# Moving the expert-weight split into the attention phase, spreading the first pair's layernorm and gate fills over separate PSUM banks, and re-timing the layernorm/gate steps against the expert products

A Trainium2 kernel in raw Bass, reviewed for correctness before it was run.

## The reference

~~~python
import numpy as np
import jax
import jax.numpy as jnp
def _softmax(x, axis=-1):
    return jax.nn.softmax(x, axis=axis)
def _gelu(x):
    return jax.nn.gelu(x, approximate=True)
def _silu(x):
    return jax.nn.silu(x)
def _sigmoid(x):
    return jax.nn.sigmoid(x)
def _layernorm(x, axis=-1, eps=1e-05):
    m = jnp.mean(x, axis=axis, keepdims=True)
    v = jnp.var(x, axis=axis, keepdims=True)
    return (x - m) / jnp.sqrt(v + eps)
def _scatter_add(tgt, idx, src, axis=0):
    return tgt.at[idx].add(src)
def _segment_sum(src, seg, n):
    return jax.ops.segment_sum(src, seg, n)
kernel_name = 'mk_early_fusion_d1_tok_img256_r4_fdeaf4'
def setup_inputs(seed: int=0):
    np.random.seed(seed)
    _w = jnp.asarray
    def _rec_inputs():
        import jax
        import jax.numpy as jnp
        _rk = jax.random.key(seed)
        x = -7.10856e-05 + 0.999911 * jax.random.normal(jax.random.fold_in(_rk, 1), (8, 64, 128, 64), jnp.float32)
        txt = -0.000161634 + 0.479995 * jax.random.normal(jax.random.fold_in(_rk, 2), (8, 32, 64), jnp.float32)
        return (x, txt)
    x, txt = _rec_inputs()
    def _L0_tok_setup():
        import jax, jax.numpy as jnp
        import numpy as np
        PATCH_LEN = 16
        STRIDE = 8
        PAD = 8
        key = jax.random.key(seed)
        k1, k2 = jax.random.split(key)
        x = jax.random.normal(k1, (32, 64, 128, 64), dtype=jnp.float32)
        in_feat = 64 * (PATCH_LEN // 2 + 1) * 2
        W = jax.random.normal(k2, (64, in_feat), dtype=jnp.float32) * 0.02
        return {'x': x, 'W': W}
    _L0_tok_all = _L0_tok_setup()
    _L0_tok_in = {k: v for k, v in _L0_tok_all.items() if k in ('W',)}
    del _L0_tok_all
    def _L0_attn_setup():
        import jax, jax.numpy as jnp
        import numpy as np
        DIM = 64
        NUM_HEADS = 4
        HEAD_DIM = DIM // NUM_HEADS
        SCALE = HEAD_DIM ** (-0.5)
        key = jax.random.key(seed)
        k1, k2, k3, k4 = jax.random.split(key, 4)
        B, N, C = (2, 1024, DIM)
        x = jax.random.normal(k1, (B, N, C), dtype=jnp.float32)
        w_qkv = jax.random.normal(k2, (3 * C, C), dtype=jnp.float32) * C ** (-0.5)
        w_proj = jax.random.normal(k3, (C, C), dtype=jnp.float32) * C ** (-0.5)
        b_proj = jax.random.normal(k4, (C,), dtype=jnp.float32) * 0.02
        return {'x': x, 'w_qkv': w_qkv, 'w_proj': w_proj, 'b_proj': b_proj}
    _L0_attn_all = _L0_attn_setup()
    _L0_attn_in = {k: v for k, v in _L0_attn_all.items() if k in ('w_qkv', 'w_proj', 'b_proj')}
    del _L0_attn_all
    def _L0_ffn_setup():
        import jax, jax.numpy as jnp
        import numpy as np
        B, T, D, H, E = (16, 1024, 64, 128, 8)
        key = jax.random.key(seed)
        ks = jax.random.split(key, 5)
        x = jax.random.normal(ks[0], (B, T, D), dtype=jnp.float32)
        gate_w = jax.random.normal(ks[1], (D, E), dtype=jnp.float32) * 0.02
        gate_b = jnp.zeros((E,), dtype=jnp.float32)
        W1 = jax.random.normal(ks[2], (E, D, H), dtype=jnp.float32) * 0.02
        b1 = jnp.zeros((E, H), dtype=jnp.float32)
        W2 = jax.random.normal(ks[3], (E, H, D), dtype=jnp.float32) * 0.02
        b2 = jnp.zeros((E, D), dtype=jnp.float32)
        return {'x': x, 'gate_w': gate_w, 'gate_b': gate_b, 'W1': W1, 'b1': b1, 'W2': W2, 'b2': b2}
    _L0_ffn_all = _L0_ffn_setup()
    _L0_ffn_in = {k: v for k, v in _L0_ffn_all.items() if k in ('gate_w', 'gate_b', 'W1', 'b1', 'W2', 'b2')}
    del _L0_ffn_all
    return {'x': x, 'txt': txt, 'L0_tok_W': _L0_tok_in['W'], 'L0_attn_w_qkv': _L0_attn_in['w_qkv'], 'L0_attn_w_proj': _L0_attn_in['w_proj'], 'L0_attn_b_proj': _L0_attn_in['b_proj'], 'L0_ffn_gate_w': _L0_ffn_in['gate_w'], 'L0_ffn_gate_b': _L0_ffn_in['gate_b'], 'L0_ffn_W1': _L0_ffn_in['W1'], 'L0_ffn_b1': _L0_ffn_in['b1'], 'L0_ffn_W2': _L0_ffn_in['W2'], 'L0_ffn_b2': _L0_ffn_in['b2']}
def reference(x, txt, L0_tok_W, L0_attn_w_qkv, L0_attn_w_proj, L0_attn_b_proj, L0_ffn_gate_w, L0_ffn_gate_b, L0_ffn_W1, L0_ffn_b1, L0_ffn_W2, L0_ffn_b2):
    import jax
    import jax.numpy as jnp
    def _L0_tok_ref(x, W):
        import jax, jax.numpy as jnp
        import numpy as np
        PATCH_LEN = 16
        STRIDE = 8
        PAD = 8
        B, C, T, V = x.shape
        xp = jnp.pad(x, ((0, 0), (0, 0), (0, PAD), (0, 0)), mode='edge')
        Tp = T + PAD
        N = (Tp - PATCH_LEN) // STRIDE + 1
        idx = jnp.arange(N)[:, None] * STRIDE + jnp.arange(PATCH_LEN)[None, :]
        patches = xp[:, :, idx, :]
        patches = jnp.transpose(patches, (0, 4, 2, 3, 1))
        xf = jnp.fft.rfft(patches, axis=-2, norm='ortho')
        F = xf.shape[-2]
        x_real = xf.real.reshape(B, V, N, F * C)
        x_imag = xf.imag.reshape(B, V, N, F * C)
        x_emb = jnp.concatenate([x_real, x_imag], axis=-1)
        x_emb = x_emb @ W.T
        return x_emb.reshape(B, V * N, -1)
    def _L0_attn_ref(x, w_qkv, w_proj, b_proj):
        import jax, jax.numpy as jnp
        import numpy as np
        DIM = 64
        NUM_HEADS = 4
        HEAD_DIM = DIM // NUM_HEADS
        SCALE = HEAD_DIM ** (-0.5)
        B, N, C = x.shape
        H, D = (NUM_HEADS, HEAD_DIM)
        qkv = x @ w_qkv.T
        qkv = qkv.reshape(B, N, 3, H, D).transpose(2, 0, 3, 1, 4)
        q, k, v = (qkv[0], qkv[1], qkv[2])
        attn = jnp.einsum('bhnd,bhmd->bhnm', q, k) * SCALE
        attn = jax.nn.softmax(attn, axis=-1)
        out = jnp.einsum('bhnm,bhmd->bhnd', attn, v)
        out = out.transpose(0, 2, 1, 3).reshape(B, N, C)
        out = out @ w_proj.T + b_proj
        return out
    def _L0_ffn_ref(x, gate_w, gate_b, W1, b1, W2, b2):
        import jax, jax.numpy as jnp
        import numpy as np
        B, T, D, H, E = (16, 1024, 64, 128, 8)
        Bb, Tt, Dd = x.shape
        Ee = gate_w.shape[1]
        xf = x.reshape(-1, Dd)
        N = xf.shape[0]
        logits = xf @ gate_w + gate_b
        probs = jax.nn.softmax(logits, axis=-1)
        top2_vals, top2_idx = jax.lax.top_k(probs, 2)
        cw = jnp.zeros((N, Ee), dtype=xf.dtype).at[jnp.arange(N)[:, None], top2_idx].add(top2_vals)
        def step(acc, params):
            w1, bb1, w2, bb2, we = params
            h = jax.nn.gelu(xf @ w1 + bb1, approximate=False)
            y = h @ w2 + bb2
            return (acc + we[:, None] * y, None)
        out, _ = jax.lax.scan(step, jnp.zeros_like(xf), (W1, b1, W2, b2, cw.T))
        return out.reshape(Bb, Tt, Dd)
    h = _L0_tok_ref(x, L0_tok_W)
    h = jnp.concatenate([h, txt], axis=1)
    h = h + _L0_attn_ref(_layernorm(h, axis=-1), L0_attn_w_qkv, L0_attn_w_proj, L0_attn_b_proj)
    h = h + _L0_ffn_ref(_layernorm(h, axis=-1), L0_ffn_gate_w, L0_ffn_gate_b, L0_ffn_W1, L0_ffn_b1, L0_ffn_W2, L0_ffn_b2)
    return h
_drawn_inputs = setup_inputs
def setup_inputs(seed=0):
    import zlib
    import numpy as np
    out = dict(_drawn_inputs(seed))
    spreads = {'L0_ffn_gate_b': (0.0, 0.1), 'L0_ffn_b1': (0.0, 0.8), 'L0_ffn_b2': (0.0, 0.1)}
    factors = {'L0_ffn_W1': 7.059, 'L0_ffn_W2': 6.027}
    for name, (base, spread) in spreads.items():
        noise = np.random.default_rng([zlib.crc32(name.encode()), seed]).standard_normal(out[name].shape)
        drawn = base * np.exp(spread * noise) if base else spread * noise
        out[name] = jnp.asarray(drawn.astype(out[name].dtype))
    for name, factor in factors.items():
        out[name] = (out[name] * factor).astype(out[name].dtype)
    return out
~~~

## The kernel before

This version passed the check below.

Parts that the change does not touch are left out, as marked.

~~~python
from contextlib import ExitStack
import concourse.bass as bass
from concourse import mybir
F32 = mybir.dt.float32
BF16 = mybir.dt.bfloat16
ALU = mybir.AluOpType
ACT = mybir.ActivationFunctionType
AX = mybir.AxisListType
P = 128
B, C, T, V = 8, 64, 128, 64
TXT = 32
D = 64
PATCH, STRIDE = 16, 8
NPATCH = T // STRIDE
NFREQ = PATCH // 2 + 1
IMG = V * NPATCH
L = IMG + TXT
H, DH = 4, 16
E, HID = 8, 128
PAIRS = B // 2
CH = L // 3
NCH = 3
QTP = IMG // P + 1
LP = QTP * P
KT = IMG // P
HALF = IMG // 2
SCALE = float(DH) ** -0.5
EPS = 1e-5
ROWS = 6 * DH
UNITS = NCH * (1 + KT * H)
GROUPS = NCH * KT
QT = H * KT
MAXU = 2 * QT + 2 + NCH
PARTS = [(0, 0), (0, 1), (1, 0), (0, 2), (1, 1), (2, 0)]
C_ID, C_CENTRE, C_MEAN, C_DEN, C_FOLD, C_DFT, C_ORDER, C_TAIL = 0, 128, 256, 384, 512, 576, 592, 600
C_COLS = 632
AT_VALUES = [0, 3]
AT_RECIP = 5
AT_FINISH = [14, 17, 20, 23, 26, 29]
AT_TOKENISE = [42, 47, 50, 53, 56, 59, 62, 65, 68]
AT_REFINE = 80
FIRST_MAX = 14
AT_SHIFT = FIRST_MAX + 71
AT_PROJECT = [90, 93, 96]
PV_LAG = 2 * H
N_SETUP = 11
SHIFT_DMAS = 3
N_FFN = 8
PRESETS = 20
USES = {"tokenise": 9, "project": 3, "values": 2, "shift": 1, "finish": 6}
def build(nc, x, txt, tok_w, w_qkv, w_proj, b_proj, gate_w, gate_b, w1, b1, w2, b2, consts, out):
    with ExitStack() as ctx:
        def sb(name, shape, dt=F32):
            return ctx.enter_context(nc.sbuf_tensor(name, shape, dt))
        def bank(name):
            return ctx.enter_context(nc.psum_tensor(name, [P, 512], F32))
        def sem(name):
            return ctx.enter_context(nc.semaphore(name))
        cw_dram = nc.dram_tensor("gates_by_expert", [E, B * L], F32, kind="Internal").ap()
# ... lines 60 to 66 left out
        v_in = sb("v_in", [D, 2, D])
        proj_in = sb("proj_in", [D, H, 32])
        qkT = sb("qkT", [P, P])
        vT = sb("vT", [P, 2, D])
        projT = sb("projT", [P, D])
        proj_bias = sb("proj_bias", [P, 1])
        gate_sb = sb("gate_sb", [P, E])
        gate_bias = sb("gate_bias", [P, E])
        w1_sb = sb("w1_sb", [P, E, HID])
        w2_sb = sb("w2_sb", [P, E, D])
        biases = sb("biases", [P, E + E // 2])
        b1_sb, b2_sb = biases[:, 0:E], biases[:, E:E + E // 2]
        bias_in = sb("bias_in", [E + E // 2, P])
        tok_m = sb("tok_m", [P, 8, D])
        h2_all = sb("h2_all", [P, PAIRS, L])
        banks = [bank(f"bank{i}") for i in range(8)]
        score_bank = banks[0:3]
        o_bank = banks[3]
        max_bank = banks[4:7]
# ... lines 86 to 93 left out
        side_free = sem("side_free")
        rstd_act = sem("rstd_act")
        rstd_dve = sem("rstd_dve")
        xn_ready = sem("xn_ready")
        h_copied = sem("h_copied")
        h_stored = sem("h_stored")
        part1_done = sem("part1_done")
        part2_done = sem("part2_done")
        part3_done = sem("part3_done")
        stacked = sem("stacked")
        v_ready = sem("v_ready")
        max_scores = sem("max_scores")
        max_done = sem("max_done")
        neg_max = sem("neg_max")
        shift_step = sem("shift_step")
        shifted = sem("shifted")
        scores_ready = sem("scores_ready")
        exp_done = sem("exp_done")
        pv_done = sem("pv_done")
# ... lines 113 to 119 left out
        def sb1(name, shape, dt=F32):
            return phase1.enter_context(nc.sbuf_tensor(name, shape, dt))
# ... lines 122 to 191 left out
        NEXT = ("values", "maxima", "shift")
        BESIDE = {0: NEXT + ("project", "tokenise"), "odd": NEXT + ("load", "project", "finish"),
                  "even": NEXT + ("project", "finish", "tokenise"), 5: NEXT + ("project", "finish"),
                  6: NEXT + ("finish",), 7: ("finish",)}
        def run_phase1(eng, attend_unit, side, after_slot):
            def slot(b, par, q, g, stages):
                for u in range(UNITS):
# ... lines 199 to 231 left out
            for i in range(USES["finish"]):
                side("finish", i, 7, 1, 3, g7 + USES["finish"])
        def at_least(eng, s, value):
            if not isinstance(value, int) or value > 0:
                eng.wait_ge(s, value)
        def full(eng, i, g):
            eng.wait_ge(side_full, g + i + 1)
            return side_bank
        def freed(eng, i, g):
            at_least(eng, side_free, g + i + 1)
        X_DMAS = 9
        chunk = [slice(c * CH, (c + 1) * CH) for c in range(NCH)]
        def guess_rstd(act, var, rstd, rstd_sq, n, done):
# ... lines 245 to 247 left out
            act.wait_ge(done, 3 * n + 2)
            nc.scalar.activation(rstd_sq[:, :], rstd[:, :], ACT.Square).then_inc(done, 1)
        def refine_rstd(dve, var, rstd, rstd_sq, c, n, guessed, done):
            dve.wait_ge(guessed, 3 * n + 3)
# ... lines 252 to 254 left out
            nc.vector.scalar_tensor_tensor(out=rstd[:, chunk[c]], in0=rstd_sq[:, chunk[c]], scalar=1.5,
                                           in1=rstd[:, chunk[c]], op0=ALU.add, op1=ALU.mult).then_inc(done, 1)
        with nc.Block() as block:
            @block.sync
            def _(sp):
                def load_x(pair):
                    for bp in range(2):
                        src = x[bass.ds(2 * pair + bp, 1)].rearrange("o c t v -> (o c) t v")
                        for th in range(2):
# ... lines 264 to 267 left out
                            sp.dma_start(xt[bp][part, NPATCH, :, :],
                                         src[:, T - 1:T, :].broadcast_to([C, 4, V])).then_inc(x_loaded, 16)
                    sp.dma_start(text_in[:, :, :], txt[bass.ds(2 * pair, 2)].rearrange("b t d -> t b d"))\
                      .then_inc(x_loaded, 16)
# ... lines 272 to 286 left out
                for half in range(2):
                    rows = slice(D * half, D * half + D)
                    sp.dma_start(proj_bias[rows, :], b_proj.rearrange("(n o) -> n o", o=1)).then_inc(ffn_loaded, 16)
                    sp.dma_start(gate_sb[rows, :], gate_w).then_inc(ffn_loaded, 16)
                    sp.dma_start(w1_sb[rows, :, :], w1.rearrange("e c n -> c e n")).then_inc(ffn_loaded, 16)
                sp.dma_start(gate_bias[:, :], gate_b.rearrange("(o e) -> o e", o=1).broadcast_to([P, E]))\
                  .then_inc(ffn_loaded, 16)
# ... lines 294 to 302 left out
                def side(stage, i, t, par, pair, g):
# ... lines 304 to 332 left out
                    elif stage == "finish" and i == 5 and par == 1:
# ... lines 334 to 337 left out
                        if not (isinstance(t, int) and t == B - 1):
                            sp.wait_ge(xn_ready, pair + 2)
                            sp.dma_start(h_res[:, :], h_new[:, :]).then_inc(h_copied, 16)
                run_phase1(nc.sync, attend_unit, side, lambda b, par: None)
                sp.wait_ge(ffn_loaded, 16 * N_FFN)
            @block.gpsimd
            def _(pool):
                def side(stage, i, t, par, pair, g):
                    if stage == "refine":
                        for c in range(NCH):
                            pool.wait_ge(rstd_dve, 2 * (NCH * pair + c + 1))
                            last = nc.gpsimd.tensor_tensor(xn[:, chunk[c]], xc[:, chunk[c]], rstd[:, chunk[c]], ALU.mult)
                        last.then_inc(xn_ready, 1)
                    elif stage == "project":
                        pool.wait_ge(part2_done, NCH * t + i + 1)
                        at_least(pool, stacked, 16 * 12 * t)
                        nc.gpsimd.tensor_tensor(qk_part[2][:, chunk[i]], qk_rest[:, chunk[i]], qk_part[1][:, chunk[i]],
                                                ALU.subtract).then_inc(part3_done, 1)
                    elif stage == "finish" and i % 2 == 0:
                        freed(pool, i, g)
# ... lines 358 to 362 left out
            def _(act):
# ... lines 364 to 369 left out
                nc.scalar.activation(biases[:, :], banks[0][:, 2 * P:2 * P + E + E // 2], ACT.Copy)
                nc.scalar.activation(projT[:, :], banks[0][:, P + D:P + 2 * D], ACT.Copy).then_inc(setup_done, 1)
                def evacuate_o(b, par, qc):
                    act.wait_ge(o_ready, NCH * b + qc + 1)
                    nc.scalar.activation(ot[par][:, chunk[qc]], o_bank[:, 0:CH], ACT.Copy).then_inc(o_free, 1)
                def attend_unit(b, par, u, g):
                    qc, r = divmod(u, 1 + KT * H)
                    act.wait_ge(scores_ready, UNITS * b + u + 1)
                    src = score_bank[u % 3][:, 0:CH]
                    if r == 0:
                        nc.scalar.activation(probs_tail[qc][:, :], src, ACT.Exp, scale=SCALE).then_inc(exp_done, 1)
                        return
                    kt, h = divmod(r - 1, H)
                    group = KT * qc + kt
                    if h == 0:
                        at_least(act, pv_done, GROUPS * b + group - 2)
                    nc.scalar.activation(probs[:, group % 3, h, :], src, ACT.Exp, scale=SCALE).then_inc(exp_done, 1)
                    if r == 6 and qc > 0:
                        evacuate_o(b, par, qc - 1)
                def side(stage, i, t, par, pair, g):
                    if stage == "project":
                        bank = full(act, i, g)
                        at_least(act, stacked, 16 * 12 * t)
                        nc.scalar.activation(qk_part[0][:, chunk[i]], bank[:, 0:CH], ACT.Copy).then_inc(part1_done, 1)
                    elif stage == "values":
                        bank = full(act, i, g)
# ... lines 396 to 404 left out
                    elif stage == "tokenise" and i in (0, 2):
                        bank = full(act, i, g)
                        at_least(act, h_copied, 16 * pair)
                        cols, n = (slice(0, HALF), HALF) if i == 0 else (slice(IMG, L), TXT)
                        nc.scalar.activation(h_new[:, cols], bank[:, 0:n], ACT.Copy).then_inc(side_free, 1)
                    elif stage == "tokenise" and 3 <= i < 6:
                        c = i - 3
                        bank = full(act, i, g)
                        nc.scalar.activation(xc[:, chunk[c]], bank[:, 0:CH], ACT.Copy)
                        nc.scalar.activation(sq[:, chunk[c]], bank[:, 0:CH], ACT.Square).then_inc(side_free, 1)
                    elif stage == "finish" and i % 2 == 0:
                        bank = full(act, i, g)
                        nc.scalar.activation(recip[:, chunk[i // 2]], bank[:, 0:CH], ACT.Copy).then_inc(side_free, 1)
                    elif stage == "tokenise" and i == 8:
                        freed(act, 8, g)
# ... lines 420 to 422 left out
            def _(dve):
# ... lines 424 to 438 left out
                nc.vector.tensor_copy(tok_m[:, :, :].rearrange("p k d -> p d k"),
                                      banks[1][:, :].rearrange("p (d k) -> p d k", k=8)).then_inc(setup_done, 1)
                def side(stage, i, t, par, pair, g):
                    if stage == "recip":
                        dve.wait_ge(den_moved, 16 * (t + 1))
# ... lines 444 to 473 left out
                    elif stage == "shift":
                        bank = full(dve, 0, g)
                        at_least(dve, shifted, 16 * SHIFT_DMAS * t)
                        src = bank[0:H * QTP, 0:P]
                        nc.vector.tensor_copy(m_part[:, 0, :], src).then_inc(shift_step, 1)
                        dve.wait_ge(shift_step, 3 * t + 1)
                        nc.vector.tensor_tensor(m_rest[:, :], src, m_part[:, 0, :], ALU.subtract)\
# ... lines 481 to 486 left out
                    elif stage == "project":
# ... lines 488 to 490 left out
                        nc.vector.tensor_tensor(qk_rest[:, chunk[i]], side_bank[:, 0:CH], qk_part[0][:, chunk[i]],
                                                ALU.subtract).then_inc(side_free, 1)
                        freed(dve, i, g)
                        nc.vector.tensor_copy(qk_part[1][:, chunk[i]], qk_rest[:, chunk[i]]).then_inc(part2_done, 1)
# ... lines 495 to 498 left out
                    elif stage == "tokenise" and i >= 6:
                        c = i - 6
                        bank = full(dve, i, g)
                        nc.vector.tensor_scalar(var[:, chunk[c]], bank[:, 0:CH], EPS, None, ALU.add).then_inc(side_free, 1)
                    elif stage == "finish":
                        c = i // 2
                        if i % 2 == 1:
                            bank = full(dve, i, g)
                            rows = slice(D * par, D * par + D)
                            dve.wait_ge(h_copied, 16 * (pair + 1))
                            dve.wait_ge(ffn_loaded, 16 * N_FFN)
                            nc.vector.scalar_tensor_tensor(out=h_res[rows, chunk[c]], in0=bank[rows, 0:CH],
                                                           scalar=proj_bias[rows, :], in1=h_res[rows, chunk[c]],
                                                           op0=ALU.add, op1=ALU.add).then_inc(side_free, 1)
                run_phase1(nc.vector, lambda b, par, u, g: None, side, lambda b, par: None)
            @block.tensor
            def _(pe):
                pe.wait_ge(setup_loaded, 16 * N_SETUP)
                nc.tensor.transpose(banks[0][:, 0:P], qkv_in[:, :, :].rearrange("p a c -> p (a c)"), ident)
                nc.tensor.transpose(banks[0][:, P:P + D], v_in[:, :, :].rearrange("p a c -> p (a c)"), ident[0:D, 0:D])
                nc.tensor.transpose(banks[0][:, P + D:P + 2 * D], proj_in[:, :, :].rearrange("p h d -> p (h d)"),
                                    ident[0:D, 0:D])
                nc.tensor.transpose(banks[0][:, 2 * P:2 * P + E + E // 2], bias_in[:, :],
                                    ident[0:E + E // 2, 0:E + E // 2]).then_inc(setup_psum, 1)
# ... lines 523 to 530 left out
                def heads_times_v(b, par, group, g):
                    qc, kt = divmod(group, KT)
                    pe.wait_ge(exp_done, UNITS * b + (1 + KT * H) * qc + 1 + H * kt + H)
                    if kt == 0:
                        at_least(pe, o_free, NCH * b + qc)
# ... lines 536 to 542 left out
                    if kt == KT - 1:
                        nc.tensor.matmul(o_bank[:, 0:CH], v_tail[par][:, :], probs_tail[qc][:, :], start=False, stop=True,
                                         skip_group_check=True).then_inc(o_ready, 1)
                def attend_unit(b, par, u, g):
                    qc, r = divmod(u, 1 + KT * H)
                    if u == 0:
# ... lines 549 to 563 left out
                def embed(half, part):
# ... lines 565 to 571 left out
                    return last
                def side(stage, i, t, par, pair, g):
                    rows = None if par is None else slice(D * par, D * par + D)
                    if stage == "maxima":
# ... lines 576 to 615 left out
                    elif stage == "project":
                        if i == 0:
                            pe.wait_ge(xn_ready, pair + 1)
                        last = nc.tensor.matmul(bank[:, 0:CH], qkT[rows, :], xn[rows, chunk[i]], start=True, stop=True)
                    elif stage == "values":
# ... lines 621 to 651 left out
        TILES = 2 * KT + 2
# ... lines 653 to 655 left out
        rest = sb("rest", [P, TILES, E])
        hit = sb("hit", [P, TILES, E])
        first_hot = sb("first_hot", [P, TILES, E])
        top = sb("top", [P, TILES, 1])
        total = sb("total", [P, TILES, 1])
        cw_t = sb("cw_t", [P, P])
        cw_tail = sb("cw_tail", [2 * E, TXT])
        x01 = sb("x01", [P, B, L], BF16)
        x02 = sb("x02", [P, B, L], BF16)
        w01, w10, w20 = [sb(name, [P, E, HID], BF16) for name in ("w01", "w10", "w20")]
        y2, xc2, sq2, var2 = sb("y2", [P, L]), sb("xc2", [P, L]), sb("sq2", [P, L]), sb("var2", [P, L])
        rstd2, rstd2_sq = sb("rstd2", [P, L]), sb("rstd2_sq", [P, L])
        x_part = [sb(f"x_part{i}", [P, L], BF16) for i in range(3)]
        x_rest = sq2
        cwb = [sb(f"cwb{i}", [P, E // 2, L]) for i in range(2)]
        h2 = [sb(f"h2_{i}", [D, L]) for i in range(2)]
        hid = sb("hid", [P, 4, CH])
        prod = sb("prod", [P, 4, CH])
        acc = sb("acc", [P, 2, L])
        outs = [sb(f"outs{i}", [P, KT, D]) for i in range(2)]
        out_tail = [sb(f"out_tail{i}", [TXT, D]) for i in range(2)]
        norm_full = sem("norm_full")
        norm_read = sem("norm_read")
        rstd2_act = sem("rstd2_act")
        rstd2_dve = sem("rstd2_dve")
        y2_ready = sem("y2_ready")
        x_part0 = sem("x_part0")
        x_split = sem("x_split")
        x_stacked = sem("x_stacked")
        w_split = sem("w_split")
        gate_step = sem("gate_step")
        gate_exp = sem("gate_exp")
        cw_stored = sem("cw_stored")
        cw_loaded = [sem("cw_loaded0"), sem("cw_loaded1")]
        h2_loaded = [sem("h2_loaded0"), sem("h2_loaded1")]
        hid_full = sem("hid_full")
        gelu_done = sem("gelu_done")
        y_full = sem("y_full")
        y_read = sem("y_read")
# ... lines 695 to 699 left out
        X_STACKS = 8
        KPB = NCH * E
        YPB = KPB // 2
        NORM_FILLS = 2 * NCH + 2
        GATES, TURN = 2 * NCH, 2 * NCH + 1
        CHOICE = 17
        order = cst[:, C_ORDER:C_ORDER + E]
        AT_NORM = {0: [("centre", 0)], 1: [("centre", 1)], 2: [("centre", 2)],
                   3: [("mean", 0)], 4: [("mean", 1)], 5: [("mean", 2)], 6: [("ln", 0)], 7: [("exp", 0)],
                   8: [("refine", 0)], 9: [("refine", 1)], 10: [("refine", 2)], 12: [("gates", 0)],
                   13: [("choose", 0), ("split", 0)], 14: [("choose", 1), ("split", 1)],
                   15: [("choose", 2), ("split", 2)], 16: [("choose", 3)], 17: [("choose", 4)], 18: [("choose", 5)],
                   19: [("turn", 0)]}
        FOLD_LAST, FOLD_FIRST = 6, 20
        def run_phase2(eng, product, norm_step, fold_batch):
            def pair(n):
                ends = isinstance(n, int) and n == PAIRS - 1
                for m in range(2 * YPB):
                    bp, place = divmod(m, YPB)
                    c, k = divmod(place, 4)
                    product(2 * n + bp, bp, c, k, n)
                    if not ends:
                        for name, i in AT_NORM.get(m, []):
                            norm_step(name, i, n + 1)
                    if m == FOLD_LAST and not (isinstance(n, int) and n == 0):
                        fold_batch(2 * n - 1, 1, NORM_FILLS * (n + 1) + (0 if ends else 2 * NCH))
                    if m == FOLD_FIRST:
                        fold_batch(2 * n, 0, NORM_FILLS * (n + 1) + (0 if ends else NORM_FILLS))
            for m in sorted(AT_NORM):
                for name, i in AT_NORM[m]:
                    norm_step(name, i, 0)
            pair(0)
            with eng.Fori(1, PAIRS - 1) as n:
                pair(n)
            pair(PAIRS - 1)
        def over_slots(ap):
            return ap.unsqueeze(1).broadcast_to([P, TILES, E])
        def over_experts(ap):
            return ap.broadcast_to([P, TILES, E])
        with nc.Block() as block:
            @block.sync
            def _(sp):
                def stack(p):
                    sp.wait_ge(x_split, 3 * p + 3)
                    for bp in range(2):
# ... lines 745 to 748 left out
                def store_gates(p):
                    sp.wait_ge(norm_read, NORM_FILLS * (p + 1))
                    for bp in range(2):
                        first = L * (2 * p + bp)
# ... lines 753 to 757 left out
                def load_gates(b):
                    at_least(sp, y_read, YPB * (b - 1))
                    for o in range(2):
                        src = cw_dram.rearrange("(k o) (b l) -> o b k l", o=2, b=B)[o, b]
                        sp.dma_start(cwb[b % 2][D * o:D * o + D, :, :],
                                     src.unsqueeze(0).broadcast_to([D, E // 2, L])).then_inc(cw_loaded[b % 2], 16)
                def load_h2(b):
                    rows = slice(D * (b % 2), D * (b % 2) + D)
# ... lines 766 to 791 left out
            def _(pool):
                def product(b, bp, c, k, n):
                    if k == 0:
                        return
# ... lines 796 to 803 left out
                    if k == 3:
# ... lines 805 to 807 left out
                        nc.gpsimd.tensor_tensor(acc[0:D, bp, chunk[c]], acc[0:D, bp, chunk[c]], h2[bp][:, chunk[c]],
                                                ALU.add).then_inc(summed, 1)
                def norm_step(name, i, p):
                    if name == "refine":
                        if i == 0:
                            at_least(pool, x_split, 3 * p)
                            at_least(pool, norm_full, NORM_FILLS * p)
                        pool.wait_ge(rstd2_dve, 3 * (NCH * p + i + 1))
                        nc.gpsimd.tensor_tensor(y2[:, chunk[i]], xc2[:, chunk[i]], rstd2[:, chunk[i]], ALU.mult)\
                          .then_inc(y2_ready, 1)
                run_phase2(nc.gpsimd, product, norm_step, lambda b, bp, fills: None)
            @block.scalar
            def _(act):
                def product(b, bp, c, k, n):
                    for e in (2 * k, 2 * k + 1):
                        act.wait_ge(hid_full, KPB * b + E * c + e + 1)
                        at_least(act, y_full, YPB * b + (E * c + e) // 2 - 1)
                        nc.scalar.activation(hid[:, e % 4, :], banks[e % 4][:, 0:CH], ACT.Gelu,
                                             bias=b1_sb[:, e:e + 1]).then_inc(gelu_done, 1)
                def norm_step(name, i, p):
                    if name == "centre":
                        if i == 0:
                            at_least(act, x_split, 3 * p)
                        act.wait_ge(norm_full, NORM_FILLS * p + i + 1)
                        nc.scalar.activation(xc2[:, chunk[i]], banks[7][:, 0:CH], ACT.Copy)
                        nc.scalar.activation(sq2[:, chunk[i]], banks[7][:, 0:CH], ACT.Square).then_inc(norm_read, 1)
                    elif name == "ln":
                        act.wait_ge(norm_read, NORM_FILLS * p + 2 * NCH)
                        nc.scalar.activation(rstd2_sq[:, :], var2[:, :], ACT.Ln).then_inc(rstd2_act, 1)
                    elif name == "exp":
                        act.wait_ge(rstd2_act, 2 * p + 1)
                        nc.scalar.activation(rstd2[:, :], rstd2_sq[:, :], ACT.Exp, scale=-0.5).then_inc(rstd2_act, 1)
                    elif name == "gates":
                        act.wait_ge(y2_ready, NCH * p + NCH)
                        at_least(act, x_stacked, 16 * X_STACKS * p)
                        nc.scalar.activation(x_part[0][:, :], y2[:, :], ACT.Copy).then_inc(x_part0, 1)
                    elif (name, i) == ("choose", 1):
                        act.wait_ge(gate_step, CHOICE * p + 2)
                        nc.scalar.activation(gate_e[:, :, :], gate_e[:, :, :], ACT.Exp).then_inc(gate_exp, 1)
                def evacuate_out(b, bp, fills):
                    act.wait_ge(out_full, b + 1)
                    nc.scalar.activation(outs[bp][:, :, :].rearrange("p t c -> p (t c)"), banks[6][:, :], ACT.Copy)
                    nc.scalar.activation(out_tail[bp][:, :], banks[7][0:TXT, 0:D], ACT.Copy).then_inc(out_read, 1)
                run_phase2(nc.scalar, product, norm_step, evacuate_out)
                evacuate_out(B - 1, 1, 0)
            @block.vector
            def _(dve):
                v = nc.vector
                v.memset(logits[:, :, :], 0.0).then_inc(zeroed, 1)
                v.memset(gate_pair[:, :, :], 0.0).then_inc(zeroed, 1)
                dve.wait_ge(zeroed, 2)
                for bp in range(2):
                    rows = slice(D * bp, D * bp + D)
                    v.tensor_copy(gate_pair[rows, bp, :], gate_sb[rows, :]).then_inc(zeroed, 1)
                def split_weights():
                    rest_w = acc[:, :, :].rearrange("p b l -> p (b l)")[:, 0:E * HID].rearrange("p (e n) -> p e n", e=E)
                    low, high = slice(0, D), slice(D, P)
                    v.tensor_copy(w01[:, :, :], w1_sb[:, :, :]).then_inc(w_split, 1)
                    dve.wait_ge(w_split, 1)
                    v.tensor_tensor(rest_w, w1_sb[:, :, :], w01[:, :, :], ALU.subtract).then_inc(w_split, 1)
                    dve.wait_ge(w_split, 2)
                    v.tensor_copy(w10[:, :, :], rest_w).then_inc(w_split, 1)
                    dve.wait_ge(w_split, 3)
                    v.tensor_tensor(w20[low, :, :], rest_w[low], w10[low, :, :], ALU.subtract).then_inc(w_split, 1)
                    v.tensor_copy(w20[high, :, :], w01[high, :, :]).then_inc(w_split, 1)
                    dve.wait_ge(w_split, 5)
                    v.tensor_copy(w01[high, :, :], w10[high, :, :]).then_inc(w_split, 1)
                    dve.wait_ge(w_split, 6)
                    v.tensor_copy(w10[high, :, :], w20[high, :, :]).then_inc(w_split, 1)
                def product(b, bp, c, k, n):
                    if (c, k) == (0, 0):
                        dve.wait_ge(cw_loaded[bp], 16 * 2 * (n + 1))
                    dve.wait_ge(y_full, YPB * b + 4 * c + k + 1)
                    at_least(dve, summed, YPB * b + 4 * (c - 1) + max(k, 1))
                    v.scalar_tensor_tensor(out=prod[:, k, :], in0=banks[4 + k % 2][:, 0:CH], scalar=b2_sb[:, k:k + 1],
                                           in1=cwb[bp][:, k, chunk[c]], op0=ALU.add, op1=ALU.mult).then_inc(y_read, 1)
                lg = logits[:, :, :]
                CHOOSE = [
# ... lines 886 to 898 left out
                    lambda: v.tensor_tensor(hit[:, :, :], hit[:, :, :], first_hot[:, :, :], ALU.add),
                    lambda: v.tensor_reduce(total[:, :, :], gate_e[:, :, :], AX.X, ALU.add),
                    lambda: v.reciprocal(total[:, :, :], total[:, :, :]),
                    lambda: v.tensor_tensor(hit[:, :, :], hit[:, :, :], gate_e[:, :, :], ALU.mult),
                    lambda: v.tensor_tensor(hit[:, :, :], hit[:, :, :], over_experts(total[:, :, :]), ALU.mult),
                ]
                def norm_step(name, i, p):
                    if name == "mean":
                        dve.wait_ge(norm_full, NORM_FILLS * p + NCH + i + 1)
                        v.tensor_scalar(var2[:, chunk[i]], banks[7][:, 0:CH], EPS, None, ALU.add).then_inc(norm_read, 1)
                        if isinstance(p, int) and p == 0 and i == NCH - 1:
                            split_weights()
                    elif name == "refine":
                        dve.wait_ge(rstd2_act, 2 * p + 2)
                        c, done = chunk[i], 3 * (NCH * p + i)
                        v.tensor_tensor(rstd2_sq[:, c], rstd2[:, c], rstd2[:, c], ALU.mult).then_inc(rstd2_dve, 1)
                        dve.wait_ge(rstd2_dve, done + 1)
                        v.scalar_tensor_tensor(out=rstd2_sq[:, c], in0=var2[:, c], scalar=-0.5, in1=rstd2_sq[:, c],
                                               op0=ALU.mult, op1=ALU.mult).then_inc(rstd2_dve, 1)
                        dve.wait_ge(rstd2_dve, done + 2)
                        v.scalar_tensor_tensor(out=rstd2[:, c], in0=rstd2_sq[:, c], scalar=1.5, in1=rstd2[:, c],
                                               op0=ALU.add, op1=ALU.mult).then_inc(rstd2_dve, 1)
                    elif name == "gates":
                        dve.wait_ge(norm_full, NORM_FILLS * p + GATES + 1)
                        for bp in range(2):
                            v.tensor_tensor(logits[:, KT * bp:KT * bp + KT, :],
                                            banks[7][:, 0:P].rearrange("p (t b e) -> p b t e", b=2, e=E)[:, bp],
                                            gate_bias[:, :].unsqueeze(1).broadcast_to([P, KT, E]), ALU.add)
                        v.tensor_tensor(logits[0:TXT, 2 * KT:TILES, :],
                                        banks[7][0:TXT, P:P + 2 * E].rearrange("p (b e) -> p b e", e=E),
                                        gate_bias[0:TXT, :].unsqueeze(1).broadcast_to([TXT, 2, E]), ALU.add)\
                          .then_inc(norm_read, 1)
                    elif name == "choose":
                        if i == 0:
                            dve.wait_ge(norm_read, NORM_FILLS * p + GATES + 1)
                        for j in range(3 * i, min(3 * i + 3, CHOICE)):
                            if j > 0:
                                dve.wait_ge(gate_step, CHOICE * p + j)
                            if j == 13:
# ... lines 938 to 946 left out
                        else:
                            dve.wait_ge(x_split, 3 * p + 2)
                            ins = v.tensor_tensor(x_part[2][:, :], x_rest[:, :], x_part[1][:, :], ALU.subtract)
                        ins.then_inc(x_split, 1)
                    elif name == "turn":
                        dve.wait_ge(norm_full, NORM_FILLS * p + TURN + 1)
                        at_least(dve, cw_stored, 16 * 3 * p)
                        v.tensor_copy(cw_t[:, :], banks[7][:, 0:P])
                        v.tensor_copy(cw_tail[:, :], banks[7][0:2 * E, P:P + TXT]).then_inc(norm_read, 1)
                run_phase2(nc.vector, product, norm_step, lambda b, bp, fills: None)
            @block.tensor
            def _(pe):
                def experts_out(b, bp, c, k):
                    pe.wait_ge(gelu_done, KPB * b + E * c + 2 * k + 2)
                    at_least(pe, y_read, YPB * b + 4 * c + k - 1)
                    for o in range(2):
                        e = 2 * k + o
                        last = nc.tensor.matmul(banks[4 + k % 2][D * o:D * o + D, 0:CH], w2_sb[:, e, :],
                                                hid[:, e % 4, :], start=True, stop=True)
                    last.then_inc(y_full, 1)
                def product(b, bp, c, k, n):
                    if (bp, c, k) == (0, 0, 0):
                        pe.wait_ge(x_stacked, 16 * X_STACKS * (n + 1))
                        if isinstance(n, int) and n == 0:
                            pe.wait_ge(w_split, 7)
                    for e in (2 * k, 2 * k + 1):
                        at_least(pe, gelu_done, KPB * b + E * c + e - 3)
# ... lines 974 to 979 left out
                        experts_out(b, bp, c, k - 1)
                    elif c > 0:
                        experts_out(b, bp, c - 1, 3)
                    elif bp > 0 or not (isinstance(n, int) and n == 0):
                        experts_out(b - 1, 1 - bp, NCH - 1, 3)
                def norm_step(name, i, p):
                    fill = {"centre": i, "mean": NCH + i, "gates": GATES, "turn": TURN}.get(name)
                    if fill is None:
                        return
                    bank = banks[7]
                    at_least(pe, norm_read, NORM_FILLS * p + fill)
                    if name == "centre":
                        if i == 0:
                            at_least(pe, out_read, 2 * p - 3)
                        last = nc.tensor.matmul(bank[:, 0:CH], centre,
                                                h2_all[:, bass.ds(p, 1), chunk[i]].rearrange("p o l -> p (o l)"),
                                                start=True, stop=True)
                    elif name == "mean":
                        last = nc.tensor.matmul(bank[:, 0:CH], mean, sq2[:, chunk[i]], start=True, stop=True)
                    elif name == "gates":
# ... lines 1000 to 1012 left out
                    last.then_inc(norm_full, 1)
                def fold_batch(b, bp, fills):
                    pe.wait_ge(norm_read, fills)
                    at_least(pe, out_read, b)
                    pe.wait_ge(summed, YPB * (b + 1))
# ... lines 1018 to 1043 left out
_INS = ["x", "txt", "L0_tok_W", "L0_attn_w_qkv", "L0_attn_w_proj", "L0_attn_b_proj", "L0_ffn_gate_w",
        "L0_ffn_gate_b", "L0_ffn_W1", "L0_ffn_b1", "L0_ffn_W2", "L0_ffn_b2"]
def kernel(**inputs):
# ... lines 1047 to 1052 left out
    args = [nc.dram_tensor(n, a.shape, mybir.dt.from_np(a.dtype), kind="ExternalInput").ap() for n, a in arrays.items()]
    out = nc.dram_tensor("out_0", (B, L, D), F32, kind="ExternalOutput").ap()
# ... lines 1055 to 1057 left out
~~~

## The change

The change shortens the start of the FFN phase. The three-way BF16 split of `w1_sb` now runs on the vector engine in the middle of the last attention batch, with `xc` as scratch. The first pair's layernorm and gate fills each get their own PSUM bank, so the tensor engine need not wait for bank 7 to be read between fills. In the steady loop the vector and Pool engines take each layernorm step before the product of the same place, and the later steps move down one place.

~~~diff
--- before.py
+++ after.py
@@ -72,8 +72,9 @@
         proj_bias = sb("proj_bias", [P, 1])
         gate_sb = sb("gate_sb", [P, E])
         gate_bias = sb("gate_bias", [P, E])
         w1_sb = sb("w1_sb", [P, E, HID])
+        w01, w10, w20 = [sb(name, [P, E, HID], BF16) for name in ("w01", "w10", "w20")]
         w2_sb = sb("w2_sb", [P, E, D])
         biases = sb("biases", [P, E + E // 2])
         b1_sb, b2_sb = biases[:, 0:E], biases[:, E:E + E // 2]
         bias_in = sb("bias_in", [E + E // 2, P])
@@ -99,8 +100,9 @@
         h_stored = sem("h_stored")
         part1_done = sem("part1_done")
         part2_done = sem("part2_done")
         part3_done = sem("part3_done")
+        w_split = sem("w_split")
         stacked = sem("stacked")
         v_ready = sem("v_ready")
         max_scores = sem("max_scores")
         max_done = sem("max_done")
@@ -509,9 +511,28 @@
                             dve.wait_ge(ffn_loaded, 16 * N_FFN)
                             nc.vector.scalar_tensor_tensor(out=h_res[rows, chunk[c]], in0=bank[rows, 0:CH],
                                                            scalar=proj_bias[rows, :], in1=h_res[rows, chunk[c]],
                                                            op0=ALU.add, op1=ALU.add).then_inc(side_free, 1)
-                run_phase1(nc.vector, lambda b, par, u, g: None, side, lambda b, par: None)
+                def attend_unit(b, par, u, g):
+                    if not (isinstance(b, int) and b == B - 1 and u == UNITS // 2):
+                        return
+                    rest = xc[:, 0:E * HID].rearrange("p (e n) -> p e n", e=E)
+                    low, high = slice(0, D), slice(D, P)
+                    v = nc.vector
+                    dve.wait_ge(xn_ready, PAIRS)
+                    v.tensor_copy(w01[:, :, :], w1_sb[:, :, :]).then_inc(w_split, 1)
+                    dve.wait_ge(w_split, 1)
+                    v.tensor_tensor(rest, w1_sb[:, :, :], w01[:, :, :], ALU.subtract).then_inc(w_split, 1)
+                    dve.wait_ge(w_split, 2)
+                    v.tensor_copy(w10[:, :, :], rest).then_inc(w_split, 1)
+                    dve.wait_ge(w_split, 3)
+                    v.tensor_tensor(w20[low, :, :], rest[low], w10[low, :, :], ALU.subtract).then_inc(w_split, 1)
+                    v.tensor_copy(w20[high, :, :], w01[high, :, :]).then_inc(w_split, 1)
+                    dve.wait_ge(w_split, 5)
+                    v.tensor_copy(w01[high, :, :], w10[high, :, :]).then_inc(w_split, 1)
+                    dve.wait_ge(w_split, 6)
+                    v.tensor_copy(w10[high, :, :], w20[high, :, :]).then_inc(w_split, 1)
+                run_phase1(nc.vector, attend_unit, side, lambda b, par: None)
             @block.tensor
             def _(pe):
                 pe.wait_ge(setup_loaded, 16 * N_SETUP)
                 nc.tensor.transpose(banks[0][:, 0:P], qkv_in[:, :, :].rearrange("p a c -> p (a c)"), ident)
@@ -661,9 +682,8 @@
         cw_t = sb("cw_t", [P, P])
         cw_tail = sb("cw_tail", [2 * E, TXT])
         x01 = sb("x01", [P, B, L], BF16)
         x02 = sb("x02", [P, B, L], BF16)
-        w01, w10, w20 = [sb(name, [P, E, HID], BF16) for name in ("w01", "w10", "w20")]
         y2, xc2, sq2, var2 = sb("y2", [P, L]), sb("xc2", [P, L]), sb("sq2", [P, L]), sb("var2", [P, L])
         rstd2, rstd2_sq = sb("rstd2", [P, L]), sb("rstd2_sq", [P, L])
         x_part = [sb(f"x_part{i}", [P, L], BF16) for i in range(3)]
         x_rest = sq2
@@ -681,9 +701,8 @@
         y2_ready = sem("y2_ready")
         x_part0 = sem("x_part0")
         x_split = sem("x_split")
         x_stacked = sem("x_stacked")
-        w_split = sem("w_split")
         gate_step = sem("gate_step")
         gate_exp = sem("gate_exp")
         cw_stored = sem("cw_stored")
         cw_loaded = [sem("cw_loaded0"), sem("cw_loaded1")]
@@ -705,23 +724,25 @@
         CHOICE = 17
         order = cst[:, C_ORDER:C_ORDER + E]
         AT_NORM = {0: [("centre", 0)], 1: [("centre", 1)], 2: [("centre", 2)],
                    3: [("mean", 0)], 4: [("mean", 1)], 5: [("mean", 2)], 6: [("ln", 0)], 7: [("exp", 0)],
-                   8: [("refine", 0)], 9: [("refine", 1)], 10: [("refine", 2)], 12: [("gates", 0)],
-                   13: [("choose", 0), ("split", 0)], 14: [("choose", 1), ("split", 1)],
-                   15: [("choose", 2), ("split", 2)], 16: [("choose", 3)], 17: [("choose", 4)], 18: [("choose", 5)],
-                   19: [("turn", 0)]}
-        FOLD_LAST, FOLD_FIRST = 6, 20
-        def run_phase2(eng, product, norm_step, fold_batch):
+                   9: [("refine", 0)], 10: [("refine", 1)], 11: [("refine", 2)], 13: [("gates", 0)],
+                   14: [("choose", 0), ("split", 0)], 15: [("choose", 1), ("split", 1)],
+                   16: [("choose", 2), ("split", 2)], 17: [("choose", 3)], 18: [("choose", 4)], 19: [("choose", 5)],
+                   20: [("turn", 0)]}
+        FOLD_LAST, FOLD_FIRST = 6, 21
+        def run_phase2(eng, product, norm_step, fold_batch, step_first=False):
             def pair(n):
                 ends = isinstance(n, int) and n == PAIRS - 1
                 for m in range(2 * YPB):
                     bp, place = divmod(m, YPB)
                     c, k = divmod(place, 4)
-                    product(2 * n + bp, bp, c, k, n)
-                    if not ends:
-                        for name, i in AT_NORM.get(m, []):
-                            norm_step(name, i, n + 1)
+                    if not step_first:
+                        product(2 * n + bp, bp, c, k, n)
+                    for name, i in [] if ends else AT_NORM.get(m, []):
+                        norm_step(name, i, n + 1)
+                    if step_first:
+                        product(2 * n + bp, bp, c, k, n)
                     if m == FOLD_LAST and not (isinstance(n, int) and n == 0):
                         fold_batch(2 * n - 1, 1, NORM_FILLS * (n + 1) + (0 if ends else 2 * NCH))
                     if m == FOLD_FIRST:
                         fold_batch(2 * n, 0, NORM_FILLS * (n + 1) + (0 if ends else NORM_FILLS))
@@ -731,8 +752,10 @@
             pair(0)
             with eng.Fori(1, PAIRS - 1) as n:
                 pair(n)
             pair(PAIRS - 1)
+        def norm_bank(p, fill):
+            return banks[fill] if isinstance(p, int) and p == 0 else banks[7]
         def over_slots(ap):
             return ap.unsqueeze(1).broadcast_to([P, TILES, E])
         def over_experts(ap):
             return ap.broadcast_to([P, TILES, E])
@@ -814,9 +837,9 @@
                             at_least(pool, norm_full, NORM_FILLS * p)
                         pool.wait_ge(rstd2_dve, 3 * (NCH * p + i + 1))
                         nc.gpsimd.tensor_tensor(y2[:, chunk[i]], xc2[:, chunk[i]], rstd2[:, chunk[i]], ALU.mult)\
                           .then_inc(y2_ready, 1)
-                run_phase2(nc.gpsimd, product, norm_step, lambda b, bp, fills: None)
+                run_phase2(nc.gpsimd, product, norm_step, lambda b, bp, fills: None, step_first=True)
             @block.scalar
             def _(act):
                 def product(b, bp, c, k, n):
                     for e in (2 * k, 2 * k + 1):
@@ -828,10 +851,11 @@
                     if name == "centre":
                         if i == 0:
                             at_least(act, x_split, 3 * p)
                         act.wait_ge(norm_full, NORM_FILLS * p + i + 1)
-                        nc.scalar.activation(xc2[:, chunk[i]], banks[7][:, 0:CH], ACT.Copy)
-                        nc.scalar.activation(sq2[:, chunk[i]], banks[7][:, 0:CH], ACT.Square).then_inc(norm_read, 1)
+                        src = norm_bank(p, i)[:, 0:CH]
+                        nc.scalar.activation(xc2[:, chunk[i]], src, ACT.Copy)
+                        nc.scalar.activation(sq2[:, chunk[i]], src, ACT.Square).then_inc(norm_read, 1)
                     elif name == "ln":
                         act.wait_ge(norm_read, NORM_FILLS * p + 2 * NCH)
                         nc.scalar.activation(rstd2_sq[:, :], var2[:, :], ACT.Ln).then_inc(rstd2_act, 1)
                     elif name == "exp":
@@ -858,23 +882,8 @@
                 dve.wait_ge(zeroed, 2)
                 for bp in range(2):
                     rows = slice(D * bp, D * bp + D)
                     v.tensor_copy(gate_pair[rows, bp, :], gate_sb[rows, :]).then_inc(zeroed, 1)
-                def split_weights():
-                    rest_w = acc[:, :, :].rearrange("p b l -> p (b l)")[:, 0:E * HID].rearrange("p (e n) -> p e n", e=E)
-                    low, high = slice(0, D), slice(D, P)
-                    v.tensor_copy(w01[:, :, :], w1_sb[:, :, :]).then_inc(w_split, 1)
-                    dve.wait_ge(w_split, 1)
-                    v.tensor_tensor(rest_w, w1_sb[:, :, :], w01[:, :, :], ALU.subtract).then_inc(w_split, 1)
-                    dve.wait_ge(w_split, 2)
-                    v.tensor_copy(w10[:, :, :], rest_w).then_inc(w_split, 1)
-                    dve.wait_ge(w_split, 3)
-                    v.tensor_tensor(w20[low, :, :], rest_w[low], w10[low, :, :], ALU.subtract).then_inc(w_split, 1)
-                    v.tensor_copy(w20[high, :, :], w01[high, :, :]).then_inc(w_split, 1)
-                    dve.wait_ge(w_split, 5)
-                    v.tensor_copy(w01[high, :, :], w10[high, :, :]).then_inc(w_split, 1)
-                    dve.wait_ge(w_split, 6)
-                    v.tensor_copy(w10[high, :, :], w20[high, :, :]).then_inc(w_split, 1)
                 def product(b, bp, c, k, n):
                     if (c, k) == (0, 0):
                         dve.wait_ge(cw_loaded[bp], 16 * 2 * (n + 1))
                     dve.wait_ge(y_full, YPB * b + 4 * c + k + 1)
@@ -904,11 +913,10 @@
                 ]
                 def norm_step(name, i, p):
                     if name == "mean":
                         dve.wait_ge(norm_full, NORM_FILLS * p + NCH + i + 1)
-                        v.tensor_scalar(var2[:, chunk[i]], banks[7][:, 0:CH], EPS, None, ALU.add).then_inc(norm_read, 1)
-                        if isinstance(p, int) and p == 0 and i == NCH - 1:
-                            split_weights()
+                        v.tensor_scalar(var2[:, chunk[i]], norm_bank(p, NCH + i)[:, 0:CH], EPS, None, ALU.add)\
+                          .then_inc(norm_read, 1)
                     elif name == "refine":
                         dve.wait_ge(rstd2_act, 2 * p + 2)
                         c, done = chunk[i], 3 * (NCH * p + i)
                         v.tensor_tensor(rstd2_sq[:, c], rstd2[:, c], rstd2[:, c], ALU.mult).then_inc(rstd2_dve, 1)
@@ -919,14 +927,15 @@
                         v.scalar_tensor_tensor(out=rstd2[:, c], in0=rstd2_sq[:, c], scalar=1.5, in1=rstd2[:, c],
                                                op0=ALU.add, op1=ALU.mult).then_inc(rstd2_dve, 1)
                     elif name == "gates":
                         dve.wait_ge(norm_full, NORM_FILLS * p + GATES + 1)
+                        bank = norm_bank(p, GATES)
                         for bp in range(2):
                             v.tensor_tensor(logits[:, KT * bp:KT * bp + KT, :],
-                                            banks[7][:, 0:P].rearrange("p (t b e) -> p b t e", b=2, e=E)[:, bp],
+                                            bank[:, 0:P].rearrange("p (t b e) -> p b t e", b=2, e=E)[:, bp],
                                             gate_bias[:, :].unsqueeze(1).broadcast_to([P, KT, E]), ALU.add)
                         v.tensor_tensor(logits[0:TXT, 2 * KT:TILES, :],
-                                        banks[7][0:TXT, P:P + 2 * E].rearrange("p (b e) -> p b e", e=E),
+                                        bank[0:TXT, P:P + 2 * E].rearrange("p (b e) -> p b e", e=E),
                                         gate_bias[0:TXT, :].unsqueeze(1).broadcast_to([TXT, 2, E]), ALU.add)\
                           .then_inc(norm_read, 1)
                     elif name == "choose":
                         if i == 0:
@@ -952,9 +961,9 @@
                         dve.wait_ge(norm_full, NORM_FILLS * p + TURN + 1)
                         at_least(dve, cw_stored, 16 * 3 * p)
                         v.tensor_copy(cw_t[:, :], banks[7][:, 0:P])
                         v.tensor_copy(cw_tail[:, :], banks[7][0:2 * E, P:P + TXT]).then_inc(norm_read, 1)
-                run_phase2(nc.vector, product, norm_step, lambda b, bp, fills: None)
+                run_phase2(nc.vector, product, norm_step, lambda b, bp, fills: None, step_first=True)
             @block.tensor
             def _(pe):
                 def experts_out(b, bp, c, k):
                     pe.wait_ge(gelu_done, KPB * b + E * c + 2 * k + 2)
@@ -985,10 +994,13 @@
                 def norm_step(name, i, p):
                     fill = {"centre": i, "mean": NCH + i, "gates": GATES, "turn": TURN}.get(name)
                     if fill is None:
                         return
-                    bank = banks[7]
-                    at_least(pe, norm_read, NORM_FILLS * p + fill)
+                    bank = norm_bank(p, fill)
+                    if not (isinstance(p, int) and p == 0):
+                        pe.wait_ge(norm_read, NORM_FILLS * p + fill)
+                    elif name == "mean":
+                        pe.wait_ge(norm_read, NORM_FILLS * p + i + 1)
                     if name == "centre":
                         if i == 0:
                             at_least(pe, out_read, 2 * p - 3)
                         last = nc.tensor.matmul(bank[:, 0:CH], centre,
~~~

## The check

The check is the build for the chip, then a run in the instruction-level simulator with its race detector on. The run must end, and the outputs must be finite and agree with the reference within bounds. The ways it can end:

A. it passes
B. a data race: two accesses to the same memory (SBUF, PSUM or DRAM) that nothing orders, a PSUM bank conflict among them
C. a semaphore race: a wait that different increments can meet, or an increment or clear that is not ordered with a wait and can change what the wait sees
D. deadlock or hang: instructions wait on each other for ever, whether the build finds the cycle, the simulator stops, or the run times out
E. NaN or inf turns up in an output or on the way
F. wrong values: finite, but they differ from the reference by more than the check allows
G. a read of memory that was never written or still holds another tile's data, or an access out of bounds
H. the build refuses the kernel: no space, an operand or instruction that the hardware rules do not allow, or a check of the builder such as low-precision accumulation
I. the chip stops the program with an error

## The review, before the run

**Least trusted: `norm_read` at pair 0.** Two engines increment this semaphore. ACT does so after each centre fill (`sq2[:, chunk[i]] ... .then_inc(norm_read, 1)`). DVE does so after each mean, gates and turn fill.

Before the change, PE waited `NORM_FILLS * p + fill` ahead of every fill. At most one increment was therefore outstanding, and a count identified one reader.

For pair 0 the centre fills no longer wait, and mean `i` waits only `pe.wait_ge(norm_read, NORM_FILLS * p + i + 1)`, which is 1, 2 and 3. The wait has to mean "ACT has written `sq2` chunk i". Traced:

- PE issues centre 0, 1 and 2 into banks 0, 1 and 2, so `norm_full` reaches 3. ACT works through them at two activations each.
- Mean 0 waits for 1. Only ACT's centre 0 can supply it, because DVE has nothing to read yet. Safe.
- Mean 0 raises `norm_full` to 4. DVE's `dve.wait_ge(norm_full, NORM_FILLS * p + NCH + i + 1)` is met, so DVE writes `var2` chunk 0 and increments `norm_read`. Nothing orders this after ACT's centre 1 or 2.
- Mean 1 waits for 2. ACT centre 0 plus ACT centre 1 meets it, and so does ACT centre 0 plus DVE mean 0. The second leaves `sq2` chunk 1 possibly unwritten when PE reads it.
- Mean 2 waits for 3 and is equally ambiguous: ACT 0, ACT 1 and DVE 0 suffice without ACT centre 2.

Rough times make this practical. The Trainium skill's VectorE page gives PSUM-source costs of about 172+N cycles on ScalarE and 120+N on VectorE. With N=352 a centre costs ACT about 0.9 µs and a mean costs DVE about 0.5 µs. If centre 0 ends at t, centres 1 and 2 end near t+0.9 and t+1.8. DVE's first increment comes near t+1.2, assuming about 0.7 µs for the mean matmul. The count is then 3 while ACT is still on chunk 2.

No other wait on PE covers `sq2`. The underlying hazard is an ACT write against a PE read of `sq2`. The ambiguous wait is the more direct report.

**Closed suspicions**

- Later pairs: PE still waits `NORM_FILLS * p + fill` in full. For p=1 that is 8 or more, so all first-pair fills have been read.
- ACT `ln` waits for 6. That needs all six increments, and the seventh depends on `ln`. Sound.
- Banks 0–5 reused by products: PE waits for `x_stacked`, which follows `x_split`, `y2`, `rstd2` and `ln`, so all centre and mean reads are over. Bank 6 is next written by `fold_batch`, after `norm_read` 16. Turn stays on bank 7.
- PSUM collisions at pair 0: concurrent PE writes and ACT/DVE reads are in different banks.
- Weight split: seven increments on DVE alone, with waits at 1, 2, 3, 5 and 6, and PE waits for 7. `low`/`high` operands match in partition start.
- `xc` scratch: 8·128=1024 columns fit in 1056. Its last reader, Pool's refine, is covered by `dve.wait_ge(xn_ready, PAIRS)`. The `BESIDE` table gives batches 5–7 no tokenise work, so nothing should rewrite it.
- `w1_sb`: DVE already waited `ffn_loaded` at `16 * N_FFN` in earlier finish steps.
- If batch 7 were not a Python int, the split would never run. `BESIDE` keys 5, 6 and 7, together with the literal 7 in the closing finish loop, indicate it is peeled.
- Step order: DVE product m waits for `y_full` from PE product m+1, which follows PE norm step m. Taking step m first therefore adds no cycle. Refine 9–11, gates 13, choose 14–19, turn 20 and fold 21 keep producer before consumer.
- SBUF: the three BF16 weight tiles add 6 KiB per partition to phase 1. The full allocation is not shown, so a small doubt remains.
- Numerics: the split arithmetic is unchanged.

Chances: A 9%, B 17%, C 62%, D 3%, E 2%, F 2%, G 3%, H 2%, I 0%.

Forecast: C.

## The result

The version failed with a semaphore race.

~~~text
SemaphoreRace: DVE (I-9833) increments semaphore 134:norm_read from 3 to 4 and is not ordered after PE (I-10434)'s wait for it >= 2, which can be met by Activation (I-9144) (incremented it to 2) and also by this update: on hardware the wait may pass after either.
~~~

## The repair

A later version passed the same check. Against the failing version:

~~~diff
--- before.py
+++ after.py
@@ -993,19 +993,19 @@
                         experts_out(b - 1, 1 - bp, NCH - 1, 3)
                 def norm_step(name, i, p):
                     fill = {"centre": i, "mean": NCH + i, "gates": GATES, "turn": TURN}.get(name)
                     if fill is None:
                         return
                     bank = norm_bank(p, fill)
                     if not (isinstance(p, int) and p == 0):
                         pe.wait_ge(norm_read, NORM_FILLS * p + fill)
                     elif name == "mean":
-                        pe.wait_ge(norm_read, NORM_FILLS * p + i + 1)
+                        pe.wait_ge(norm_read, NCH)
                     if name == "centre":
                         if i == 0:
                             at_least(pe, out_read, 2 * p - 3)
                         last = nc.tensor.matmul(bank[:, 0:CH], centre,
                                                 h2_all[:, bass.ds(p, 1), chunk[i]].rearrange("p o l -> p (o l)"),
                                                 start=True, stop=True)
                     elif name == "mean":
                         last = nc.tensor.matmul(bank[:, 0:CH], mean, sq2[:, chunk[i]], start=True, stop=True)
                     elif name == "gates":
~~~

## Why

**The fault.** In the first pair's prologue, `norm_read` is raised by two engines. ACT raises it after each centre fill (`nc.scalar.activation(sq2[:, chunk[i]], src, ACT.Square).then_inc(norm_read, 1)`). DVE raises it after each mean fill, when it has written `var2`.

The failing version makes PE wait, for mean `i` of pair 0, on `pe.wait_ge(norm_read, NORM_FILLS * p + i + 1)`, that is 1, 2 and 3. The wait is meant to say that ACT has written chunk `i` of `sq2`. A count says only how many increments came, not whose they were.

**How the message comes about.**

- The wait for 2 on PE is mean 1 of pair 0. No other printed PE wait on `norm_read` has that value, since every later pair adds at least 8.
- Mean 0 waits for 1. Only ACT can supply it, because DVE waits for `norm_full` to reach `NCH + 1` = 4, and PE gives the fourth `norm_full` with mean 0 itself.
- Once mean 0 is done, DVE may increment. It does not depend on ACT's centre 1 or 2, nor on PE having passed the wait for 2. The count 2 can be ACT plus ACT, or ACT plus DVE.
- The DVE increment in the message must be the one for mean 0. DVE's increment for mean 1 needs `norm_full` 5, which PE gives only after its wait for 2, so that one is ordered.
- It went from 3 to 4, so in this run all three ACT increments came first. The run took the intended order, and the detector objected to the other one.

Mean 2's wait for 3 has the same weakness: ACT, ACT and DVE meet it without centre 2.

Before the change, PE waited `NORM_FILLS * p + fill` before every fill: 3, 4 and 5 for the means of pair 0. That released bank 7 and also put the two engines' increments in a fixed order. Giving each fill its own bank removed the need for the first, and the rewritten wait lost the second.

**The repair.** It changes one line, to `pe.wait_ge(norm_read, NCH)`. Before mean 0, DVE cannot have incremented, so 3 can come only from ACT's three centre fills. Once PE has passed that wait, all of `sq2` is written. The same wait before means 1 and 2 is already met, and DVE's later increments cannot change what it means.

This cures the fault, because every mean matmul now follows every `sq2` write. The price is that mean 0 can no longer overlap ACT's work on centres 1 and 2; that cost is not measured.

The moved weight split, the bank choice in `norm_bank`, `step_first` and the shifted `AT_NORM` places are the same in the passing version, so none of them by itself fails the check.

**Not settled.** No run shows PE reading an unwritten `sq2` chunk, and none shows how often the bad order would occur.

## On a chip

It could do harm: if DVE's first increment overtook ACT's second or third, PE could read a chunk of `sq2` that ACT had not finished writing, and the variance of the first pair would then be wrong; nothing in the printed code would report it. This rests on the code, on the tool's words "on hardware the wait may pass after either", and on the Trainium skill's page "Trainium Architecture — The Big Picture", which says the engines run independently and synchronise only through semaphores. No chip run is shown.

## The review in hindsight

The forecast was right. The deciding step was to ask who can supply each count: "Mean 1 waits for 2. ACT centre 0 plus ACT centre 1 meets it, and so does ACT centre 0 plus DVE mean 0." That is the pair of increments the tool names, at the wait it names. The choice of a semaphore race over a data race on `sq2` also held.

One supporting argument did not hold in the run. The review estimated that DVE's first increment would arrive while ACT was still on chunk 2 ("The count is then 3 while ACT is still on chunk 2"). The message has DVE going from 3 to 4, and only the mean 0 increment can be unordered there, so ACT had already made all three. The estimate was not needed, because the missing order alone is the fault.

## What to carry to other kernels

When a change drops or lowers waits on a counting semaphore, list every engine that increments it and ask, for each wait value, which sets of increments can reach it. A full wait before every step may be releasing a buffer and also keeping two producers in order; if the buffer reason goes away, the ordering still has to come from somewhere. Two ways to consider are a count that no other producer can have helped to reach when the wait first passes, as with `NCH` in the repair, and a separate semaphore for each producer (not run here); either still needs the same check. A run that happens to take the good order does not show that the wait is sound.
